# A change to a kernel

A Trainium2 kernel in raw Bass. Each change is traced through the code before it is run; then its result is given, and at the end why.

## The inputs

From the reference program:

~~~python
kernel_name = 'mk_vit_tower_cls_d1_tok_img256_r4_8f4661'
~~~

The reference program's inputs, by name, type and shape:

~~~text
x: float32 [2, 64, 64, 64]
cls_tok: float32 [1, 1, 64]
L0_tok_bases: float32 [64, 3]
L0_tok_W_spline: float32 [64, 192]
L0_tok_b_spline: float32 [64]
L0_tok_W_base: float32 [64, 64]
L0_tok_b_base: float32 [64]
L0_attn_w_qkv: float32 [192, 64]
L0_attn_w_proj: float32 [64, 64]
L0_attn_b_proj: float32 [64]
L0_attn_rel_table: float32 [169, 8]
L0_attn_rel_index: int32 [2401]
L0_ffn_Wr: float32 [64, 64]
L0_ffn_br: float32 [64]
L0_ffn_W1: float32 [64, 64, 128]
L0_ffn_b1: float32 [64, 128]
L0_ffn_W2: float32 [64, 128, 64]
L0_ffn_b2: float32 [64, 64]
~~~

## The kernel

This version passes the check below. Parts that the changes do not touch are left out, as marked.

~~~python
import struct
from contextlib import ExitStack
import concourse.bass as bass
from concourse import mybir
ALU = mybir.AluOpType
ACT = mybir.ActivationFunctionType
AX = mybir.AxisListType
F32 = mybir.dt.float32
BF16 = mybir.dt.bfloat16
I32 = mybir.dt.int32
U32 = mybir.dt.uint32
RMAX = bass.bass_isa.ReduceOp.max
P = 128
C = 64
H = 8
HD = C // H
NB = 3
B = 2
PATCHES = 64 * 64
N = PATCHES + 1
TQ = 114
CT = 4
CH = TQ * CT
NCH = 9
NT = NCH * CT
NP = NCH * CH
LASTX = PATCHES - (NCH - 1) * CH
QT = 33
# ... lines 29 to 34 stand in the diff
WS2 = 49
WIN0 = PATCHES - WS2
TABLE = 169
WIN_COLS = -(-WS2 * WS2 // P)
PARTS = 3
SROWS = PARTS * PARTS * HD
STACK = SROWS + PARTS
EPS = 1e-5
TWO_ONES = struct.unpack('<f', struct.pack('<I', 0x3F803F80))[0]
SLOTS = 2
COLUMN_GROUP = 32
HEAD_AT = 16
VW = HEAD_AT + HD + 1
EXPERTS = 64
TOP = 2
# ... lines 50 to 64 left out
def vit_layer(nc, ins, out):
    ctx = ExitStack()
    with ctx:
        def keep(name, shape, dt=F32):
            return ctx.enter_context(nc.sbuf_tensor(name, shape, dt))
# ... lines 70 to 75 left out
        t["window"] = keep("window", [WS2, H, WS2])
        t["qk_parts"] = dram("qk_parts", (B, PARTS, P, NP), BF16)
        t["v_rows"] = dram("v_rows", (B, NP, C))
# ... lines 79 to 87 left out
        t["voided"] = nc.alloc_semaphore("voided")
        t["packed"] = nc.alloc_semaphore("packed_w")
        with ExitStack() as stacks:
            def pairs(name, shape, dt=F32):
                return [[stacks.enter_context(nc.sbuf_tensor(f"{name}{u}{p}", shape, dt)) for p in range(2)] for u in range(SLOTS)]
            t["q_stack"] = pairs("q_stack", [STACK, NP], BF16)
            t["k_stack"] = pairs("k_stack", [STACK, KW], BF16)
            t["v_head"] = pairs("v_head", [P, KB, VW])
            t["v_cls"] = [stacks.enter_context(nc.sbuf_tensor(f"v_cls{u}", [P, VW], F32)) for u in range(SLOTS)]
            t["win_head"] = pairs("win_head", [WS2, P])
# ... lines 98 to 104 stand in the diff
            attend(nc, ins, t)
        t["at_f"] = keep("at_f", [P, B * NT, TOP])
        t["slots"] = keep("slots", [P, B * NT, TOP], I32)
        t["rows"] = keep("rows", [P, B * NT, TOP], I32)
        t["gates"] = keep("gates", [P, B * NT, TOP])
        t["ids"] = keep("ids", [P, EXPERTS])
        t["moved"] = keep("moved", [P, EXPERTS])
        t["blocks"] = dram("blocks", (2, BLOCKS), I32)
# ... lines 113 to 118 stand in the diff
        ctx.enter_context(nc.cleanup_on_exit())
        def sb(name, shape, dt=F32):
            return ctx.enter_context(nc.sbuf_tensor(name, shape, dt))
        def ps(name, shape, dt=F32):
            return ctx.enter_context(nc.psum_tensor(name, shape, dt))
        def sem(name):
            return nc.alloc_semaphore(name)
# ... lines 126 to 132 stand in the diff
        qkv_raw = sb("qkv_raw", [C, 3, C])
        proj_raw = sb("proj_raw", [C, C])
        mixT = sb("mixT", [P, 2, C])
        qkvT = sb("qkvT", [C, 3 * C])
        bases = sb("bases", [P, NB])
        slope = sb("slope", [P, 2])
        bias_spline = sb("bias_spline", [P, C])
        bias_base = sb("bias_base", [P, C])
        bias_e = sb("bias_e", [P, C])
# ... lines 142 to 147 left out
        x2 = sb("x2", [P, B, PATCHES])
# ... lines 149 to 168 left out
        win_raw = sb("win_raw", [WS2, WS2, H])
# ... lines 170 to 173 left out
        cls_set, gather_set = sem("cls_set"), sem("gather_set")
# ... lines 175 to 183 left out
        w_in, ident, turned, turned_out, consts = (sem(n) for n in ("w_in", "ident", "turned", "turned_out", "consts"))
        packed = sem("packed")
        x_in = pair("x_in")
        feat_done, silu_done, mixed, h_done = pair("feat_done"), pair("silu_done"), pair("mixed"), pair("h_done")
        sum_done, mean_done, centre_done, square_done = (pair(n) for n in ("sum_done", "mean_done", "centre_done", "square_done"))
        var_done, eps_done, rstd_done, norm_done = (pair(n) for n in ("var_done", "eps_done", "rstd_done", "norm_done"))
        xnT_ps, xnT_done, qk_ps, v_ps, n_ps = (pair(n) for n in ("xnT_ps", "xnT_done", "qk_ps", "v_ps", "n_ps"))
        qk_done, qksq_done, v_done, qn_done, kn_done = (pair(n) for n in ("qk_done", "qksq_done", "v_done", "qn_done", "kn_done"))
        hi_done, rest1_done, mid_done, rest2_done, parts_done = (pair(n) for n in ("hi_done", "rest1_done", "mid_done", "rest2_done", "parts_done"))
        parts_out, v_out = pair("parts_out"), pair("v_out")
        padded, cls_in, held, packed_raw = (
# ... lines 195 to 201 stand in the diff
        cls_row = ins["cls_tok"].rearrange("a b c -> (a b) c")
        LOADS = 9
        TURNS = 6
        CLS_ROW = PATCHES - (NT - 1) * TQ
        block = ctx.enter_context(nc.Block())
        def chunks(eng, body):
            with eng.Fori(0, NCH - 1) as c:
                body(c, CH)
            body(NCH - 1, LASTX)
        def patches(c):
            return LASTX if isinstance(c, int) and c == NCH - 1 else CH
        def pipelined(eng, start, turn, tail):
            start()
            turn(0)
            with eng.Fori(1, NCH - 3) as c:
# ... lines 217 to 220 left out
        def is_first(c):
            return isinstance(c, int) and c == 0
        def has_features(c):
            return not isinstance(c, int) or c + 2 < NCH
        @block.sync
        def _(sp):
# ... lines 227 to 238 left out
            for b in range(B):
                load_x(b, slice(0, 2 * CH))
# ... lines 241 to 244 left out
            for b in range(B):
                load_x(b, slice(2 * CH, PATCHES))
            with nc.allow_non_contiguous_dma(reason="a table of 169 x 8, once"):
                load(table[:], ins["L0_attn_rel_table"].rearrange("r h -> h r"))
            sp.dma_start(b2_in[:], ins["L0_ffn_b2"]).then_inc(b2_loaded, 16)
# ... lines 250 to 252 left out
            def store(c, n):
                for b in range(B):
                    sp.wait_ge(parts_done[b], after(c))
                    sp.sem_inc(held, 1)
                    sp.dma_start(t["qk_parts"][b][:, :, bass.ds(c * CH, CH)].rearrange("s p n -> p s n"),
# ... lines 258 to 260 left out
                    sp.dma_start(t["v_rows"][b][bass.ds(c * CH, CH), :].rearrange("(i p) e -> p i e", p=TQ),
# ... lines 262 to 264 left out
                    sp.dma_start(t["q_squares"][b * H:b * H + H, bass.ds(c * CH, CH)], qn[:, b]).then_inc(qn_out[b], 16)
# ... lines 266 to 269 left out
            sp.dma_start(win_raw[:].rearrange("n m h -> n (m h)"),
                         t["window_rows"][0:WS2 * WS2, :].rearrange("(n m) h -> n (m h)", m=WS2)).then_inc(window_in, 16)
            chunks(sp, store)
            sp.wait_ge(kmax_done, B)
            for b in range(B):
                sp.dma_start(t["head_tops"][0:1, b * H:b * H + H].rearrange("a h -> h a"), kmax[:, b:b + 1]).then_inc(tops_out, 16)
            sp.wait_ge(table_done, 1)
            for b in range(B):
                sp.dma_start(t["head_tops"][1:2, b * H:b * H + H].rearrange("a h -> h a"), table_max[:]).then_inc(tops_out, 16)
            for b in range(B):
                sp.wait_ge(parts_out[b], 16 * (NCH + 1))
# ... lines 281 to 287 stand in the diff
        def _(pool):
            for b in range(B):
                for s in (eps_done, rstd_done):
                    pool.sem_inc(s[b], 1)
            nc.gpsimd.memset(identity[:], 0.0).then_inc(ident, 1)
            pool.wait_ge(ident, 1)
            nc.gpsimd.affine_select(out=identity[:], in_=identity[:], compare_op=ALU.not_equal, fill=1.0, base=0,
                                    pattern=[[-1, P]], channel_multiplier=1).then_inc(ident, 1)
# ... lines 296 to 298 left out
            whole = WS2 * WS2 // WIN_COLS
            index = ins["L0_attn_rel_index"]
            pool.dma_start(win_index[0:whole, :], index[0:whole * WIN_COLS].rearrange("(p r) -> p r", r=WIN_COLS)).then_inc(index_in, 16)
            pool.dma_start(win_index[whole:whole + 1, 0:WS2 * WS2 - whole * WIN_COLS],
                           index[whole * WIN_COLS:WS2 * WS2].rearrange("(p r) -> p r", p=1)).then_inc(index_in, 16)
            pool.wait_ge(index_in, 32)
            for r in range(WIN_COLS):
                nc.gpsimd.indirect_dma_start(out=win_bias[:, r, :], out_offset=None, in_=ins["L0_attn_rel_table"],
                                             in_offset=bass.IndirectOffsetOnAxis(ap=win_index[:, r:r + 1], axis=0)).then_inc(gathered, 16)
            cls_all, gather = t["cls_all"], t["gather"]
            nc.gpsimd.memset(cls_all[:], 0.0).then_inc(cls_set, 1)
            pool.wait_ge(cls_set, 1)
            nc.gpsimd.affine_select(out=cls_all[:].rearrange("p b j w -> p (b j) w"), in_=cls_all[:].rearrange("p b j w -> p (b j) w"),
                                    compare_op=ALU.not_equal, fill=1.0, base=HD,
                                    pattern=[[0, B * H // 2], [-1, VW]], channel_multiplier=HEAD_AT).then_inc(cls_set, 1)
# ... lines 314 to 322 left out
            nc.gpsimd.affine_select(out=heads_f[:], in_=heads_f[:], compare_op=ALU.is_ge, fill=0.0, base=0,
                                    pattern=[[-C, 2], [-HD, H]], channel_multiplier=1).then_inc(consts, 1)
            pool.wait_ge(consts, 3)
            nc.gpsimd.affine_select(out=heads_f[:], in_=heads_f[:], compare_op=ALU.is_ge, fill=0.0, base=HD - 1,
                                    pattern=[[C, 2], [HD, H]], channel_multiplier=-1).then_inc(consts, 1)
# ... lines 328 to 338 left out
            def prepare(c):
                blocks = t["slot_x"][bass.ds(c * VOIDS + VOID, VOIDS)]
                pool.dma_start(blocks.rearrange("k p c -> p k c"), void[:].rearrange("p (k c) -> p k c", c=C)).then_inc(voided, 16)
                pool.dma_start(packs[bass.ds(c * each, each), B1_ROW:P, 0:HID].rearrange("e r c -> r e c"),
                               void[0:P - B1_ROW, 0:each * HID].rearrange("r (e c) -> r e c", c=HID)).then_inc(voided, 16)
                for columns, rows, name in ((slice(0, HID), slice(0, C), "L0_ffn_W1"), (slice(HID, PACK), slice(0, P), "L0_ffn_W2")):
                    pool.dma_start(packs[bass.ds(c * each, each), rows, columns], ins[name][bass.ds(c * each, each)]).then_inc(packed_w, 16)
            pool.wait_ge(void_set, 1)
            with pool.Fori(0, NCH - 1) as c:
# ... lines 348 to 352 left out
            pool.wait_ge(b2_split, 4)
# ... lines 354 to 356 left out
        def _(act):
# ... lines 358 to 361 left out
            def features(c):
                n = patches(c)
                for b in range(B):
                    act.wait_ge(x_in[b], 32 if isinstance(c, int) and c < 2 else 64)
# ... lines 366 to 368 left out
                    for f in range(2):
                        last = nc.scalar.activation(feat[:, b, f, 0:n], x2[:, b, bass.ds(c * CH, n)], ACT.Sigmoid,
# ... lines 371 to 414 left out
        def _(dve):
# ... lines 416 to 422 left out
            nc.vector.memset(void[:], 0.0).then_inc(void_set, 1)
# ... lines 424 to 432 left out
            nc.vector.memset(qscale[0:C, :], float(HD) ** -0.5).then_inc(packed, 1)
# ... lines 434 to 444 left out
            def silu(c):
                n = patches(c)
                for b in range(B):
                    dve.wait_ge(feat_done[b], after(c))
                    nc.vector.tensor_tensor(feat[C:P, b, 1, 0:n], feat[C:P, b, 1, 0:n], x2[C:P, b, bass.ds(c * CH, n)],
                                            ALU.mult).then_inc(silu_done[b], 1)
            def tokens(b, c):
# ... lines 452 to 455 left out
                dst = h[0:TQ, bass.ds(tile, full), :]
# ... lines 457 to 464 left out
                tok = h[0:TQ, bass.ds(tile, CT), :]
# ... lines 466 to 486 left out
                dve.wait_ge(hi_done[b], after(c))
                nc.vector.tensor_tensor(rest1[:, b], qk[:, b], qkp[:, b, 0], ALU.subtract).then_inc(rest1_done[b], 1)
                dve.wait_ge(rest1_done[b], after(c))
                nc.vector.tensor_copy(qkp[:, b, 1], rest1[:, b]).then_inc(mid_done[b], 1)
                dve.wait_ge(mid_done[b], after(c))
                nc.vector.tensor_tensor(qkp[:, b, 2], rest1[:, b], qkp[:, b, 1], ALU.subtract).then_inc(parts_done[b], 1)
            def longest(c):
                for b in range(B):
# ... lines 495 to 513 stand in the diff
                dve.wait_ge(b2_split, 1)
                nc.vector.tensor_tensor(b2_rest[:], b2_in[:], b2_parts[:, 0], ALU.subtract).then_inc(b2_split, 1)
                dve.wait_ge(b2_split, 2)
                nc.vector.tensor_copy(b2_parts[:, 1], b2_rest[:]).then_inc(b2_split, 1)
                dve.wait_ge(b2_split, 3)
                nc.vector.tensor_tensor(b2_parts[:, 2], b2_rest[:], b2_parts[:, 1], ALU.subtract).then_inc(b2_split, 1)
            def start():
                silu(0)
                for b in range(B):
# ... lines 523 to 525 left out
                silu(1)
            def turn(c):
                if not is_first(c):
                    longest(c - 1)
                for b in range(B):
                    tokens(b, c + 1)
                normalise(0, c + 1)
                split(0, c)
                normalise(1, c + 1)
# ... lines 535 to 547 stand in the diff
            pipelined(dve, start, turn, tail)
            for b in range(B):
                dve.wait_ge(kn_done[b], after(NCH - 1))
                nc.vector.tensor_reduce(kmax[:, b:b + 1], kn[:, b], AX.X, ALU.max).then_inc(kmax_done, 1)
            nc.vector.tensor_scalar(table_max[:], table_max[:], 0.0, None, ALU.max).then_inc(table_done, 1)
            dve.wait_ge(window_in, 16)
            nc.vector.tensor_copy(window[:], win_raw[:].rearrange("n m h -> n h m")).then_inc(table_done, 1)
        @block.tensor
        def _(pe):
# ... lines 557 to 625 left out
            pipelined(pe, start, turn, tail)
def load_stack(sp, t, b, head, q_stack, k_stack, key0, done):
    parts = t["qk_parts"][b] if isinstance(b, int) else t["qk_parts"][bass.ds(b, 1)].rearrange("a s r n -> (a s) r n")
    for j in range(PARTS):
        rows = slice(j * PARTS * HD, (j + 1) * PARTS * HD)
        of_q = parts[j:j + 1, bass.ds(head * HD, HD), :].to_broadcast([PARTS, HD, NP])
        sp.dma_start(q_stack[rows, 0:NP], of_q).then_inc(done, 16)
        of_k = parts[:, bass.ds(head * HD + C, HD), :]
        sp.dma_start(k_stack[rows, key0:key0 + N], of_k[:, :, 0:N]).then_inc(done, 16)
# ... lines 635 to 640 stand in the diff
        ctx.enter_context(nc.cleanup_on_exit())
        def sb(name, shape, dt=F32):
            return ctx.enter_context(nc.sbuf_tensor(name, shape, dt))
        def sem(name):
            return nc.alloc_semaphore(name)
        COLS = B * H * NP // P
        shift = sb("shift", [P, COLS])
        k_top = sb("k_top", [P, 1])
        k_scale = sb("k_scale", [P, 1])
# ... lines 650 to 655 left out
        parts = sb("s_parts", [P, PARTS, COLS], BF16)
        q_stack = sb("m_q_stack", [SROWS, QT * P], BF16)
        k_stack = sb("m_k_stack", [SROWS, NP], BF16)
        row_top = sb("row_top", [P, NCH])
        row_tops = sb("row_tops", [P, QT])
        place = sb("place", [WS2, P])
        ps_s = ctx.enter_context(nc.psum_tensor("ps_s", [P, PARTS, 512], F32))
        loaded, scaled, rooted, raised, top_done, top_shared, wide_done, flagged = (sem(n) for n in (
            "loaded", "scaled", "rooted", "raised", "top_done", "top_shared", "wide_done", "flagged"))
# ... lines 665 to 671 stand in the diff
        WINDOW_TILE = (WIN0 + WS2) // P - 1
        block = ctx.enter_context(nc.Block())
        @block.sync
        def _(sp):
            sp.dma_start(shift[:], t["q_squares"].rearrange("g (s n) -> (g s) n", n=COLS)).then_inc(loaded, 16)
            per = P // (B * H)
            for n, dst in enumerate((k_top, bias_top)):
# ... lines 679 to 684 stand in the diff
                sp.sem_inc(head_out, 16)
                sp.wait_ge(prepared, 1)
                with sp.Fori(0, B) as b:
                    with sp.Fori(0, H) as n:
                        sp.wait_ge(tile_done, (b * H + n) * QT + 1)
                        sp.sem_inc(held, 1)
                        load_stack(sp, t, b, n, q_stack, k_stack, 0, stack_in)
                        sp.wait_ge(tile_done, (b * H + n) * QT + QT + 1)
                        sp.sem_inc(held, 1)
                        with nc.allow_non_contiguous_dma(reason="4097 maxima of a head"):
                            sp.dma_start(t["row_max"][bass.ds(b * H + n, 1), :].rearrange("a (i p) -> p (a i)", p=P),
                                         row_tops[:]).then_inc(head_out, 16)
                sp.wait_ge(head_out, 16 * B * H + 16)
                sp.dma_start(shift[:], t["row_max"][:, 0:NP].rearrange("g (s n) -> g s n", n=COLS)).then_inc(max_in, 16)
            with sp.Else():
                sp.sem_inc(held, 1)
            sp.wait_ge(split, 4)
            for j in range(PARTS):
                sp.dma_start(t["shift_parts"][:, j, :].rearrange("g (s n) -> g s n", n=COLS), parts[:, j, :]).then_inc(parts_out, 16)
# ... lines 704 to 711 stand in the diff
                                    pattern=[[-1, P]], channel_multiplier=1).then_inc(placed, 1)
# ... lines 713 to 728 stand in the diff
            nc.vector.tensor_scalar(shift[:], shift[:], bias_top[:], None, ALU.add).then_inc(raised, 1)
            dve.wait_ge(raised, 1)
            nc.vector.tensor_reduce(top[:], shift[:], AX.X, ALU.max).then_inc(top_done, 1)
            dve.wait_ge(top_shared, 1)
            nc.vector.tensor_scalar(wide[:], top_all[0:1, :], SAFE, None, ALU.is_gt).then_inc(wide_done, 1)
            dve.wait_ge(wide_done, 1)
            nc.vector.tensor_copy(general[:], wide[:]).then_inc(flagged, 1)
            dve.wait_ge(flagged, 1)
            wide_bound = dve.value_load(general[0:1, 0:1], min_val=0, max_val=1)
            with dve.If(wide_bound > 0):
# ... lines 739 to 741 left out
                with dve.Fori(0, B * H) as n:
                    with dve.Fori(0, QT) as i:
                        dve.wait_ge(tile_done, n * QT + i + 1)
                        for k in range(PIECES):
                            keys = CH if k < PIECES - 1 else N - (PIECES - 1) * CH
# ... lines 747 to 751 left out
                        nc.vector.tensor_reduce(row_tops[:, bass.ds(i, 1)], row_top[:], AX.X, ALU.max).then_inc(tile_done, 1)
                dve.wait_ge(max_in, 16)
                dve.sem_inc(held, 1)
            with dve.Else():
                dve.sem_inc(held, 1)
            nc.vector.tensor_scalar(parts[:, 0, :], shift[:], -1.0, None, ALU.mult).then_inc(split, 1)
            dve.wait_ge(split, 1)
            nc.vector.scalar_tensor_tensor(out=rest1[:], in0=shift[:], scalar=-1.0, in1=parts[:, 0, :], op0=ALU.mult,
                                           op1=ALU.subtract).then_inc(split, 1)
            dve.wait_ge(split, 2)
# ... lines 762 to 767 stand in the diff
            wide_bound = pe.value_load(general[0:1, 0:1], min_val=0, max_val=1)
            with pe.If(wide_bound > 0):
                pe.wait_ge(prepared, 1)
                pe.wait_ge(placed, 2)
                pe.sem_inc(held, 1)
                def tile(n, i, windowed):
                    for k in range(PIECES):
                        keys = CH if k < PIECES - 1 else N - (PIECES - 1) * CH
# ... lines 776 to 778 left out
                        last = nc.tensor.matmul(ps_s[:, k % BANKS, 0:keys], q_stack[:, bass.ds(i * P, P)],
                                                k_stack[:, k * CH:k * CH + keys], start=True, stop=not over)
                        if over:
                            at = WIN0 - k * CH
                            last = nc.tensor.matmul(ps_s[:, k % BANKS, at:at + WS2], place[:],
                                                    windowed[0], start=False, stop=True)
                        last.then_inc(piece_done, 1)
                with pe.Fori(0, B) as b:
                    with pe.Fori(0, H) as hd:
# ... lines 788 to 790 left out
                        with pe.Fori(0, WINDOW_TILE) as i:
                            tile(n, i, None)
                        bias = t["window"][:, bass.ds(hd, 1), :].rearrange("n a m -> n (a m)")
# ... lines 794 to 797 left out
def attend(nc, ins, t):
    ctx = ExitStack()
    with ctx:
        ctx.enter_context(nc.cleanup_on_exit())
        def sb(name, shape, dt=F32):
            return ctx.enter_context(nc.sbuf_tensor(name, shape, dt))
        def sem(name):
            return nc.alloc_semaphore(name)
        def pair(name):
            return [sem(f"{name}{n}") for n in range(2)]
        GROUPS = 2 * NG
        PAIRS = B * H // 2
        PER_IMAGE = H // 2 // SLOTS
        W = COLUMN_GROUP
        RING = 4
# ... lines 813 to 816 left out
        q_stack, k_stack, v_head, v_cls, win_head = (t[k] for k in ("q_stack", "k_stack", "v_head", "v_cls", "win_head"))
# ... lines 818 to 821 left out
        identity, attn, v_all, cls_all, gather = (t[k] for k in ("identity", "attn", "v_all", "cls_all", "gather"))
        ps_s = ctx.enter_context(nc.psum_tensor("ps_scores", [P, 2, KG, 512], F32))
        ps_o = ctx.enter_context(nc.psum_tensor("ps_out", [P, 2, 512], F32))
        v_in, stack_in, v_ready = t["v_in"], t["stack_in"], pair("v_ready")
        scored, exped, valued = sem("scored"), sem("exped"), sem("valued")
        parts_ready, turned, split, inverted, normed = (pair(n) for n in (
            "parts_ready", "o_turned", "o_split", "o_inverted", "normed"))
        cleared = sem("cleared")
        a_held = sem("a_held")
        LOADS = 16 * 2 * (2 * PARTS + 1)
        STAGED = 5
        PAIR_GROUPS = NCH * GROUPS
        TURNS = PAIRS // SLOTS
        START = PAIR_GROUPS + RING
# ... lines 836 to 839 left out
        def _(sp):
            def load_pair(b, j, u):
                sp.wait_ge(scored, (((b * PER_IMAGE + j) * SLOTS + u) - 1) * PAIR_GROUPS + START)
                sp.sem_inc(a_held, 1)
                for p in range(2):
                    load_stack(sp, t, b, j * 2 * SLOTS + 2 * u + p, q_stack[u][p], k_stack[u][p], KEY0, stack_in[u])
                for p in range(2):
                    load_shift(sp, t, b, j * 2 * SLOTS + 2 * u + p, q_stack[u][p], stack_in[u])
            for p in range(2):
# ... lines 849 to 854 stand in the diff
                        load_pair(b, j, u)
            sp.wait_ge(t["voided"], 16 * (2 * (NCH - 1) + 1))
# ... lines 857 to 879 stand in the diff
            with act.Fori(0, PAIRS * NCH) as k:
                for g in range(GROUPS):
                    act.wait_ge(scored, k * GROUPS + g + 1 + START)
                    act.wait_ge(valued, k * GROUPS + g - back[g] + 1 + START)
                    banks = KG if g != NG - 1 else KB % KG
                    nc.scalar.activation(probs[:, ring_at[g], 0:banks], ps_s[:, g % 2, 0:banks, 0:CH], ACT.Exp).then_inc(exped, 1)
        @block.vector
        def _(dve):
# ... lines 888 to 891 left out
            def finish(b, j, u, r, w):
                bank = (u + w) % 2
                turn_no = b * PER_IMAGE + j
                m = dve.snap(bank_turn(turn_no, u, r, w))
                dve.wait_ge(valued, (turn_no * SLOTS * NCH + u * NCH + r * 2 + w + 1) * GROUPS + START)
# ... lines 897 to 904 left out
                sums = ps_o[0:TQ, bank, 0:CT * W].rearrange("q (i p d) -> q i p d", p=2, d=HEAD_AT)
                dve.wait_ge(normed[bank], m + 1)
                nc.vector.reciprocal(inverse[0:TQ, bank], sums[:, :, :, HD:HD + 1]).then_inc(inverted[bank], 1)
                dve.wait_ge(inverted[bank], m + 1)
                dst = attn[0:TQ, bass.ds(b * NT + r * 2 * CT + w * CT, CT), bass.ds(j * (2 * SLOTS * HD) + 2 * u * HD, 2 * HD)]
                nc.vector.tensor_tensor(dst.rearrange("q i (p d) -> q i p d", p=2), sums[:, :, :, 0:HD],
                                        inverse[0:TQ, bank].to_broadcast([TQ, CT, 2, HD]), ALU.mult).then_inc(normed[bank], 1)
            with dve.Fori(0, B) as b:
                with dve.Fori(0, PER_IMAGE) as j:
                    for u in range(SLOTS):
                        with dve.Fori(0, NCH // 2) as r:
# ... lines 916 to 919 left out
        def _(pe):
            pe.sem_inc(exped, AHEAD)
            pe.sem_inc(scored, START)
            pe.sem_inc(valued, START)
            def scores(u, c, g, windowed):
                p, first = g // NG, g % NG * KG
                for s in range(min(KG, KB - first)):
                    over = windowed and first + s == (WIN0 + WS2) // P - 1
                    last = nc.tensor.matmul(ps_s[:, g % 2, s, 0:CH], k_stack[u][p][:, KEY0 + (first + s) * P:KEY0 + (first + s + 1) * P],
                                            q_stack[u][p][:, bass.ds(c * CH, CH)], start=True, stop=not over)
                    if over:
                        at = WIN0 - (NCH - 1) * CH
                        last = nc.tensor.matmul(ps_s[:, g % 2, s, at:at + WS2], win_head[u][p][:], identity[0:WS2, 0:WS2],
                                                start=False, stop=True)
                if g == GROUPS - 1:
                    for head, columns in enumerate((slice(CLS_COL, CLS_COL + 2), slice(0, CLS_COL + 1, CLS_COL))):
                        last = nc.tensor.matmul(ps_s[0:2, g % 2, KB % KG, 0:CH], k_stack[u][head][:, columns],
                                                q_stack[u][head][:, bass.ds(c * CH, CH)], start=head == 0, stop=head == 1)
                last.then_inc(scored, 1)
            def values(u, bank, g):
                p, first = g // NG, g % NG * KG
                for s in range(min(KG, KB - first)):
                    kb = first + s
                    at = W * (kb % 4)
                    last = nc.tensor.matmul(ps_o[at:at + VW, bank, 0:CH], v_head[u][p][:, kb, :], probs[:, ring_at[g], s],
                                            start=p == 0 and kb < 4, stop=p == 1 and kb > KB - 4)
                if g == GROUPS - 1:
                    last = nc.tensor.matmul(ps_o[0:VW, bank, 0:CH], v_cls[u][:], probs[:, ring_at[g], KB % KG], start=False, stop=True)
                last.then_inc(valued, 1)
            def turn(bank):
                for i in range(CT):
                    for part in range(PARTS):
                        last = nc.tensor.matmul(ps_o[0:TQ, bank, W * i:W * i + W], o_parts[:, bank, part, TQ * i:TQ * i + TQ],
                                                gather[:], start=part == 0, stop=part == PARTS - 1)
                last.then_inc(turned[bank], 1)
            def body(turn_no, u, r, w, last_pair):
                k = (turn_no * SLOTS + u) * NCH + r * 2 + w
                bank, m = (u + w) % 2, bank_turn(turn_no, u, r, w)
                ends = isinstance(r, int)
# ... lines 959 to 974 left out
            def head_pair(turn_no, u, last_pair=False):
                pe.wait_ge(v_ready[u], (turn_no + 1) * STAGED)
                pe.sem_inc(a_held, 1)
                with pe.Fori(0, NCH // 2) as r:
# ... lines 979 to 985 left out
            with pe.Fori(0, TURNS - 1) as turn_no:
# ... lines 987 to 992 left out
def tile_sems(sem, names):
    return [[sem(f"{n}{s}") for s in range(2)] for n in names]
def route(nc, ins, t):
    ctx = ExitStack()
    with ctx:
        ctx.enter_context(nc.cleanup_on_exit())
        def sb(name, shape, dt=F32):
            return ctx.enter_context(nc.sbuf_tensor(name, shape, dt))
        def ps(name, shape, dt=F32):
            return ctx.enter_context(nc.psum_tensor(name, shape, dt))
        def sem(name):
            return nc.alloc_semaphore(name)
# ... lines 1005 to 1007 left out
        R = slice(0, TQ)
# ... lines 1009 to 1029 left out
        either = sb("either", [P, 2, CT, EXPERTS], BF16)
# ... lines 1031 to 1042 left out
        count = sb("count", [P, EXPERTS])
# ... lines 1044 to 1062 left out
        TOTALS = slice(CT * EXPERTS, (CT + 1) * EXPERTS)
        w_in, consts, held, rows_set = sem("r_w_in"), sem("r_consts"), sem("r_held"), sem("rows_set")
        staged, aT_ps, aT_done, p_ps, h_done, sum_done, mean_done, centre_done, square_done, var_done = tile_sems(sem, (
            "staged", "aT_ps", "aT_done", "p_ps", "r_h_done", "r_sum_done", "r_mean_done", "r_centre_done", "r_square_done",
            "r_var_done"))
        eps_done, rstd_done, norm_done, xT_ps, xT_done, l_ps, logits_done, best_found, best_done = tile_sems(sem, (
            "r_eps_done", "r_rstd_done", "r_norm_done", "xT_ps", "xT_done", "l_ps", "logits_done", "best_found", "best_done"))
        at_done, chosen_done, either_done, kept, ranked, full_done, product_done, slot_found, slot_done, send_ready, slot_kept = tile_sems(
            sem, ("at_done", "chosen_done", "either_done", "kept", "ranked", "full_done", "product_done", "slot_found", "slot_done",
                  "send_ready", "slot_kept"))
        scattered = [sem(f"scattered{s}") for s in range(2)]
        start_done = sem("start_done")
        step, ends_done, gap_done, weight_done, blocks_out, nothing_set, tails_out = (
            sem(n) for n in ("step", "ends_done", "gap_done", "weight_done", "blocks_out", "nothing_set", "tails_out"))
        block = ctx.enter_context(nc.Block())
        def chunk(i, s):
            return bass.ds((i * 2 + s) * CT, CT) if not isinstance(i, int) else slice((i * 2 + s) * CT, (i * 2 + s + 1) * CT)
        def turns(eng, body):
            body(0)
            with eng.Fori(1, TURNS - 1) as i:
                body(i)
            body(TURNS - 1)
        def write_tails(eng, experts):
# ... lines 1086 to 1089 left out
            for e in experts:
                end = eng.value_load(ends_i[0:1, e:e + 1], min_val=0, max_val=VOID * P - P)
                eng.dma_start(flat[bass.ds(end, P)], nothing[:]).then_inc(tails_out, 16)
# ... lines 1093 to 1105 left out
        def _(pool):
# ... lines 1107 to 1118 left out
            def send(i, s):
# ... lines 1120 to 1122 left out
                for x in range(CT):
                    for k in range(TOP):
                        nc.gpsimd.indirect_dma_start(
                            out=flat, out_offset=bass.IndirectOffsetOnAxis(ap=slot_i[R, s, x, k:k + 1], axis=0),
                            in_=sent[R, s, x, :], in_offset=None).then_inc(scattered[s], 16)
            def body(i):
# ... lines 1129 to 1134 left out
                if not (isinstance(i, int) and i == 0):
# ... lines 1136 to 1143 left out
        def _(act):
# ... lines 1145 to 1148 left out
            def stage(i, s):
                act.wait_ge(aT_ps[s], before(i))
                nc.scalar.copy(attn_c[R, s], attn[R, chunk(i, s), :]).then_inc(staged[s], 1)
# ... lines 1152 to 1161 left out
            for s in range(2):
                stage(0, s)
            for s in range(2):
                turned(0, s)
            def body(i):
                first, last = (isinstance(i, int) and i == n for n in (0, TURNS - 1))
                if not last:
                    for s in range(2):
                        stage(i + 1, s)
# ... lines 1171 to 1200 left out
        def _(dve):
# ... lines 1202 to 1234 left out
            def body(i):
# ... lines 1236 to 1254 left out
                if not (isinstance(i, int) and i == 0):
# ... lines 1256 to 1296 left out
            then(nc.vector.tensor_tensor(count[R], start[R], first_slot[R], ALU.subtract))
            then(nc.vector.tensor_scalar(count[R], count[R], float(P - 1), None, ALU.add))
            then(nc.vector.tensor_copy(count_i[R, 0], count[R]))
# ... lines 1300 to 1307 left out
            H2 = slice(0, BLOCKS // 2)
# ... lines 1309 to 1330 left out
        def _(pe):
# ... lines 1332 to 1355 left out
            def body(i):
# ... lines 1357 to 1371 left out
                if not (isinstance(i, int) and i == TURNS - 1):
                    project(i + 1)
                for s in range(2):
                    pe.wait_ge(either_done[s], after(i))
                    if not (isinstance(i, int) and i == 0):
# ... lines 1377 to 1388 left out
def run_experts(nc, ins, t):
    ctx = ExitStack()
    with ctx:
        ctx.enter_context(nc.cleanup_on_exit())
        def sb(name, shape, dt=F32):
            return ctx.enter_context(nc.sbuf_tensor(name, shape, dt))
        def ps(name, shape, dt=F32):
            return ctx.enter_context(nc.psum_tensor(name, shape, dt))
        def sem(name):
            return nc.alloc_semaphore(name)
        G = 4
        SLOTS = 4
# ... lines 1401 to 1413 left out
        row_in, ones_done, held = (sem(n) for n in ("row_in", "ones_done", "e_held"))
        x_in = [sem(f"e_x_in{s}") for s in range(SLOTS)]
        pack_in = [sem(f"pack_in{s}") for s in range(SLOTS)]
        y_out = [sem(f"y_out{s}") for s in range(2)]
        xT_ps, xT_done, h_ps, h_done, y_ps, y_done = (sem(n) for n in ("e_xT_ps", "e_xT_done", "h_ps", "e_h_done", "y_ps", "y_done"))
# ... lines 1419 to 1427 left out
        matched, taken, moved = sem("matched"), sem("taken"), sem("moved_done")
        row_steps = sem("row_steps")
# ... lines 1430 to 1438 left out
        def _(pool):
            pool.wait_ge(row_in, 16)
            pool.sem_inc(held, 1)
            def weights(i):
                for s in range(SLOTS):
                    pool.wait_ge(y_ps, made(i, s - SLOTS))
                    pool.sem_inc(held, 1)
                    for x in range(G):
                        expert = pool.value_load(block_row[0:1, 0, bass.ds((i * SLOTS + s) * G + x, 1)], min_val=0, max_val=EXPERTS - 1)
                        pool.dma_start(pack[:, s, x], t["weights"][bass.ds(expert, 1)].rearrange("a p n -> p (a n)")).then_inc(pack_in[s], 16)
            with pool.Fori(0, TURNS - 1) as i:
# ... lines 1450 to 1453 left out
        def _(sp):
# ... lines 1455 to 1459 left out
            def rows(i):
                for s in range(SLOTS):
                    sp.wait_ge(xT_ps, made(i, s - SLOTS))
                    sp.sem_inc(held, 1)
                    for x in range(G):
                        place = sp.value_load(block_row[0:1, 1, bass.ds((i * SLOTS + s) * G + x, 1)], min_val=0, max_val=VOID + BLOCKS - 1)
                        sp.dma_start(xs[:, s, x], t["slot_x"][bass.ds(place, 1)].rearrange("a p c -> p (a c)")).then_inc(x_in[s], 16)
            with sp.Fori(0, TURNS - 1) as i:
# ... lines 1468 to 1475 left out
        def _(act):
# ... lines 1477 to 1482 left out
            def outputs(i, y):
# ... lines 1484 to 1487 left out
                act.dma_start(t["slot_y"][:, bass.ds((i * SLOTS + y) * G, G), :], ys[:, y % 2]).then_inc(y_out[y % 2], 16)
# ... lines 1489 to 1498 left out
            with act.Fori(0, TURNS - 2) as i:
# ... lines 1500 to 1505 left out
        def _(dve):
            dve.sem_inc(h_done, FIRST)
            R = slice(0, TQ)
# ... lines 1509 to 1515 left out
            with dve.Fori(0, MOVE_TURNS) as i:
                for g in range(SLOTS):
# ... lines 1518 to 1520 left out
                    nc.vector.tensor_tensor(is_its[R], t["ids"][R].unsqueeze(1).to_broadcast(whole),
                                            at_flat[:, bass.ds(n * PIECE, PIECE)].unsqueeze(2).to_broadcast(whole), ALU.is_equal).then_inc(matched, 1)
# ... lines 1523 to 1526 left out
                    nc.vector.tensor_reduce(moves[R, bass.ds(n * PIECE, PIECE)], its_move[R], AX.X, ALU.add).then_inc(moved, 1)
            with dve.Fori(MOVE_TURNS, TURNS - 1) as i:
# ... lines 1529 to 1548 left out
        def _(pe):
# ... lines 1550 to 1589 left out
            with pe.Fori(0, TURNS - 2) as i:
# ... lines 1591 to 1595 left out
def combine(nc, t, out):
    ctx = ExitStack()
    with ctx:
        ctx.enter_context(nc.cleanup_on_exit())
        def sb(name, shape, dt=F32):
            return ctx.enter_context(nc.sbuf_tensor(name, shape, dt))
        def sem(name):
            return nc.alloc_semaphore(name)
        TILES = B * NT
        CHUNKS = TILES // CT
        got = sb("got", [P, TILES, TOP, C])
        part = sb("part", [P, CHUNKS, TOP, CT, C])
        h, gates = t["h"], t["gates"]
        got_in = [sem(f"got_in{n}") for n in range(CHUNKS)]
        scaled, summed, h_ready, stored = (sem(n) for n in ("c_scaled", "c_summed", "h_ready", "stored"))
        CLS_ROW = PATCHES - (NT - 1) * TQ
        block = ctx.enter_context(nc.Block())
        @block.gpsimd
        def _(pool):
            rows_y = t["slot_y"].rearrange("p k c -> (p k) c")
            for i in range(TILES):
                for k in range(TOP):
                    nc.gpsimd.indirect_dma_start(
                        out=got[0:TQ, i, k, :], out_offset=None, in_=rows_y,
                        in_offset=bass.IndirectOffsetOnAxis(ap=t["rows"][0:TQ, i, k:k + 1], axis=0)).then_inc(got_in[i // CT], 16)
        @block.vector
        def _(dve):
            for n in range(CHUNKS):
                dve.wait_ge(got_in[n], 16 * TOP * CT)
                for k in range(TOP):
                    nc.vector.tensor_tensor(part[0:TQ, n, k], got[0:TQ, n * CT:n * CT + CT, k, :],
                                            gates[0:TQ, n * CT:n * CT + CT, k:k + 1].to_broadcast([TQ, CT, C]), ALU.mult).then_inc(scaled, 1)
                dve.wait_ge(scaled, 2 * n + 2)
                nc.vector.tensor_tensor(part[0:TQ, n, 0], part[0:TQ, n, 0], part[0:TQ, n, 1], ALU.add).then_inc(summed, 1)
                dve.wait_ge(summed, n + 1)
                tok = h[0:TQ, n * CT:n * CT + CT, :]
                nc.vector.tensor_tensor(tok, tok, part[0:TQ, n, 0], ALU.add).then_inc(h_ready, 1)
        @block.sync
        def _(sp):
            stores = 0
            for n in range(CHUNKS):
                b, c = divmod(n, NCH)
# ... lines 1638 to 1643 left out
                if full < CT:
                    sp.dma_start(out[b, at + full * TQ:N, :], h[0:CLS_ROW, n * CT + full, :]).then_inc(stored, 16)
# ... lines 1646 to 1651 left out
def kernel(**inputs):
# ... lines 1653 to 1661 left out
    out = nc.dram_tensor("out_tokens", (B, N, C), F32, kind="ExternalOutput").ap()
# ... lines 1663 to 1665 left out
~~~

## The check

Each version is built for the chip and then run in the instruction-level simulator with its race detector on. The run must end, and the outputs must be finite and agree with the reference within bounds. A version can fail by a data race, a semaphore race, a deadlock, NaN or inf, wrong values, a read of memory that it has not written, or a refusal by the build. The simulator fills memory that was never written with NaN and refuses most reads of bytes that still belong to an earlier tile.

## Change 1, to the kernel above

~~~diff
--- before.py
+++ after.py
@@ -29,6 +29,7 @@
 KB = PATCHES // P
 KG = 3
 NG = -(-KB // KG)
+V_PARTS = 4
 KEY0 = 8
 CLS_COL = KEY0 + PATCHES
 KW = KEY0 + CLS_COL
@@ -98,7 +99,7 @@
             t["cls_all"] = stacks.enter_context(nc.sbuf_tensor("cls_all", [2, B, H // 2, VW], F32))
             t["gather"] = stacks.enter_context(nc.sbuf_tensor("gather", [P, COLUMN_GROUP], BF16))
             t["stack_in"] = [nc.alloc_semaphore(f"stack_in{u}") for u in range(SLOTS)]
-            t["v_in"] = nc.alloc_semaphore("v_in")
+            t["v_in"] = [nc.alloc_semaphore(f"v_in{b}") for b in range(B)]
             embed_and_project(nc, ins, t)
             t["v_all"] = stacks.enter_context(nc.sbuf_tensor("v_all", [P, B, KB, C], F32))
             settle_shifts(nc, ins, t)
@@ -113,6 +114,20 @@
         route(nc, ins, t)
         run_experts(nc, ins, t)
         combine(nc, t, out)
+def prepare_stack(nc, dve, t, n, zeros_set, count):
+    u, p = divmod(n, 2)
+    k_stack, v_head = t["k_stack"][u][p], t["v_head"][u][p]
+    nc.vector.memset(k_stack[:, 0:KEY0], 0.0)
+    nc.vector.memset(k_stack[:, CLS_COL:KW], 0.0)
+    nc.vector.memset(v_head[:], 0.0).then_inc(zeros_set, 1)
+    nc.vector.memset(k_stack[C:STACK, KEY0:CLS_COL].bitcast(F32), TWO_ONES)
+    if p == 0:
+        nc.vector.memset(t["v_cls"][u][:], 0.0)
+    nc.vector.memset(t["win_head"][u][p][:], 0.0)
+    dve.wait_ge(zeros_set, count)
+    nc.vector.memset(k_stack[C:STACK, CLS_COL:CLS_COL + 1], 1.0)
+    ones = slice(p * HEAD_AT + HD, p * HEAD_AT + HD + 1)
+    nc.vector.memset(v_head[:, :, ones], 1.0)
 def embed_and_project(nc, ins, t):
     ctx = ExitStack()
     with ctx:
@@ -126,7 +141,6 @@
         def pair(name):
             return [sem(f"{name}{b}") for b in range(B)]
         h, identity, wprojT, window = (t[k] for k in ("h", "identity", "wprojT", "window"))
-        k_stack, v_head, v_cls, win_head = (t[k] for k in ("k_stack", "v_head", "v_cls", "win_head"))
         spl_raw = sb("spl_raw", [C, C, NB])
         base_raw = sb("base_raw", [C, C])
         mix_raw = sb("mix_raw", [C, 2, 2, C])
@@ -195,7 +209,7 @@
             sem(n) for n in ("padded", "cls_in", "held", "packed_raw"))
         kmax_done, table_done, tops_out = (sem(n) for n in ("kmax_done", "table_done", "tops_out"))
         qn_out = pair("qn_out")
-        zeros_set, attn_set, void_set, b2_loaded, b2_split = (sem(n) for n in ("zeros_set", "attn_set", "void_set", "b2_loaded", "b2_split"))
+        zeros_set, void_set, b2_loaded, b2_split = (sem(n) for n in ("zeros_set", "void_set", "b2_loaded", "b2_split"))
         index_clear, index_in, gathered, rows_out, window_in = (
             sem(n) for n in ("index_clear", "index_in", "gathered", "rows_out", "window_in"))
         xflat = ins["x"].rearrange("b c a w -> b c (a w)")
@@ -281,7 +295,6 @@
                 sp.wait_ge(v_out[b], 16 * (NCH + 1))
                 sp.wait_ge(qn_out[b], 16 * (NCH + 1))
             sp.wait_ge(tops_out, 16 * 2 * B)
-            sp.wait_ge(attn_set, 4 * SLOTS)
             sp.wait_ge(cls_set, 2)
             sp.wait_ge(gather_set, 6)
         @block.gpsimd
@@ -495,19 +508,6 @@
                     dve.wait_ge(n_ps[b], after(c))
                     dve.sem_inc(held, 1)
                     nc.vector.tensor_reduce(kn[:, b, bass.ds(c, 1)], ps_n[K_ROW:K_ROW + H, b, 0:CH], AX.X, ALU.max).then_inc(kn_done[b], 1)
-            def prepare_stack(n):
-                u, p = divmod(n, 2)
-                nc.vector.memset(k_stack[u][p][:, 0:KEY0], 0.0)
-                nc.vector.memset(k_stack[u][p][:, CLS_COL:KW], 0.0)
-                nc.vector.memset(v_head[u][p][:], 0.0).then_inc(zeros_set, 1)
-                nc.vector.memset(k_stack[u][p][C:STACK, KEY0:CLS_COL].bitcast(F32), TWO_ONES)
-                if p == 0:
-                    nc.vector.memset(v_cls[u][:], 0.0)
-                nc.vector.memset(win_head[u][p][:], 0.0).then_inc(attn_set, 1)
-                dve.wait_ge(zeros_set, n + 1)
-                nc.vector.memset(k_stack[u][p][C:STACK, CLS_COL:CLS_COL + 1], 1.0)
-                ones = slice(p * HEAD_AT + HD, p * HEAD_AT + HD + 1)
-                nc.vector.memset(v_head[u][p][:, :, ones], 1.0).then_inc(attn_set, 1)
             def split_b2():
                 dve.wait_ge(b2_loaded, 16)
                 nc.vector.tensor_copy(b2_parts[:, 0], b2_in[:]).then_inc(b2_split, 1)
@@ -535,13 +535,12 @@
                 if has_features(c):
                     silu(c + 2)
                 split(1, c)
-                if isinstance(c, int):
-                    prepare_stack({0: 0, NCH - 3: 1, NCH - 2: 2}[c])
+                if isinstance(c, int) and c < NCH - 2:
+                    prepare_stack(nc, dve, t, 0 if c == 0 else 1, zeros_set, c // (NCH - 3) + 1)
                 if is_first(c):
                     split_b2()
             def tail():
                 longest(NCH - 2)
-                prepare_stack(3)
                 for b in range(B):
                     split(b, NCH - 1)
                 longest(NCH - 1)
@@ -635,6 +634,15 @@
 def load_shift(sp, t, b, head, q_stack, done):
     of_shift = t["shift_parts"][bass.ds(b * H + head, 1)].rearrange("a s n -> (a s) n")
     sp.dma_start(q_stack[SROWS:STACK, 0:NP], of_shift).then_inc(done, 16)
+def load_values(sp, t, b):
+    v_rows = t["v_rows"][b]
+    part = KB // V_PARTS
+    for n in range(V_PARTS):
+        sp.dma_start(t["v_all"][:, b, n * part:(n + 1) * part, :],
+                     v_rows[n * part * P:(n + 1) * part * P].rearrange("(k p) e -> p k e", p=P)).then_inc(t["v_in"][b], 16)
+    for p in range(2):
+        sp.dma_start(t["cls_all"][p:p + 1, b, :, p * HEAD_AT:p * HEAD_AT + HD],
+                     v_rows[PATCHES:N].rearrange("a (j s d) -> a j s d", s=2, d=HD)[:, :, p, :]).then_inc(t["v_in"][b], 16)
 def settle_shifts(nc, ins, t):
     ctx = ExitStack()
     with ctx:
@@ -665,7 +673,7 @@
         split, parts_out = sem("split"), sem("s_parts_out")
         prepared, placed, stack_in, piece_done, piece_read, tile_done, head_out, max_in = (sem(n) for n in (
             "prepared", "placed", "m_stack_in", "piece_done", "piece_read", "tile_done", "head_out", "max_in"))
-        held = sem("s_held")
+        held, zeros_set = sem("s_held"), sem("s_zeros_set")
         PIECES = NCH
         BANKS = 3
         PER_HEAD = QT * PIECES
@@ -679,6 +687,7 @@
                 sp.dma_start(dst[:], t["head_tops"][n].unsqueeze(1).unsqueeze(2).to_broadcast([B * H, per, 1])).then_inc(loaded, 16)
             for p in range(2):
                 load_stack(sp, t, 0, p, t["q_stack"][0][p], t["k_stack"][0][p], KEY0, t["stack_in"][0])
+            load_values(sp, t, 0)
             sp.wait_ge(flagged, 1)
             wide_bound = sp.value_load(general[0:1, 0:1], min_val=0, max_val=1)
             with sp.If(wide_bound > 0):
@@ -704,8 +713,6 @@
             sp.wait_ge(parts_out, 16 * PARTS)
         @block.gpsimd
         def _(pool):
-            for b in range(B):
-                pool.dma_start(t["v_all"][:, b], t["v_rows"][b, 0:PATCHES].rearrange("(k p) e -> p k e", p=P)).then_inc(t["v_in"], 16)
             nc.gpsimd.memset(place[:], 0.0).then_inc(placed, 1)
             pool.wait_ge(placed, 1)
             nc.gpsimd.affine_select(out=place[:], in_=place[:], compare_op=ALU.not_equal, fill=1.0, base=P - WS2,
@@ -713,16 +720,13 @@
             pool.wait_ge(placed, 2)
             pool.wait_ge(top_done, 1)
             nc.gpsimd.partition_all_reduce(top_all[:], top[:], P, RMAX).then_inc(top_shared, 1)
-            for b in range(B):
-                for p in range(2):
-                    pool.dma_start(t["cls_all"][p:p + 1, b, :, p * HEAD_AT:p * HEAD_AT + HD],
-                                   t["v_rows"][b, PATCHES:N].rearrange("a (j s d) -> a j s d", s=2, d=HD)[:, :, p, :]).then_inc(t["v_in"], 16)
         @block.scalar
         def _(act):
             act.wait_ge(scaled, 1)
             nc.scalar.activation(shift[:], shift[:], ACT.Sqrt, scale=k_scale[:]).then_inc(rooted, 1)
         @block.vector
         def _(dve):
+            prepare_stack(nc, dve, t, 2, zeros_set, 1)
             dve.wait_ge(loaded, 48)
             nc.vector.tensor_scalar(k_scale[:], k_top[:], 1.03, None, ALU.mult).then_inc(scaled, 1)
             dve.wait_ge(rooted, 1)
@@ -762,6 +766,7 @@
             nc.vector.tensor_copy(parts[:, 1, :], rest1[:]).then_inc(split, 1)
             dve.wait_ge(split, 3)
             nc.vector.tensor_tensor(parts[:, 2, :], rest1[:], parts[:, 1, :], ALU.subtract).then_inc(split, 1)
+            prepare_stack(nc, dve, t, 3, zeros_set, 2)
         @block.tensor
         def _(pe):
             pe.wait_ge(flagged, 1)
@@ -849,6 +854,7 @@
                 load_shift(sp, t, 0, p, q_stack[0][p], stack_in[0])
             for u in range(1, SLOTS):
                 load_pair(0, 0, u)
+            load_values(sp, t, 1)
             for b in range(B):
                 with sp.Fori(1 if b == 0 else 0, PER_IMAGE) as j:
                     for u in range(SLOTS):
@@ -857,23 +863,25 @@
             sp.wait_ge(t["packed"], 16 * (2 * (NCH - 1) + 2))
         @block.gpsimd
         def _(pool):
-            pool.wait_ge(v_in, 16 * 3 * B)
-            pool.sem_inc(a_held, 1)
-            with pool.Fori(0, B) as b:
+            def stage(b, j, u):
+                pool.wait_ge(valued, (((b * PER_IMAGE + j) * SLOTS + u) - 1) * PAIR_GROUPS + START)
+                pool.sem_inc(a_held, 1)
+                nc.gpsimd.tensor_copy(v_cls[u][0:2], cls_all[:, b, bass.ds(j * SLOTS + u, 1), :].rearrange("p c w -> p (c w)")
+                                      ).then_inc(v_ready[u], 1)
+                for p in range(2):
+                    head = j * 2 * SLOTS + 2 * u + p
+                    nc.gpsimd.tensor_copy(v_head[u][p][:, :, p * HEAD_AT:p * HEAD_AT + HD],
+                                          v_all[:, b, :, bass.ds(head * HD, HD)]
+                                          ).then_inc(v_ready[u], 1)
+                    nc.gpsimd.tensor_copy(win_head[u][p][:, P - WS2:P],
+                                          t["window"][:, bass.ds(head, 1), :].rearrange("n a m -> n (a m)")
+                                          ).then_inc(v_ready[u], 1)
+            for b in range(B):
+                pool.wait_ge(v_in[b], 16 * (V_PARTS + 2))
+                pool.sem_inc(a_held, 1)
                 with pool.Fori(0, PER_IMAGE) as j:
                     for u in range(SLOTS):
-                        pool.wait_ge(valued, (((b * PER_IMAGE + j) * SLOTS + u) - 1) * PAIR_GROUPS + START)
-                        pool.sem_inc(a_held, 1)
-                        nc.gpsimd.tensor_copy(v_cls[u][0:2], cls_all[:, bass.ds(b, 1), bass.ds(j * SLOTS + u, 1), :].rearrange("p a c w -> p (a c w)")
-                                              ).then_inc(v_ready[u], 1)
-                        for p in range(2):
-                            head = j * 2 * SLOTS + 2 * u + p
-                            nc.gpsimd.tensor_copy(v_head[u][p][:, :, p * HEAD_AT:p * HEAD_AT + HD],
-                                                  v_all[:, bass.ds(b, 1), :, bass.ds(head * HD, HD)].rearrange("p a k e -> p (a k) e")
-                                                  ).then_inc(v_ready[u], 1)
-                            nc.gpsimd.tensor_copy(win_head[u][p][:, P - WS2:P],
-                                                  t["window"][:, bass.ds(head, 1), :].rearrange("n a m -> n (a m)")
-                                                  ).then_inc(v_ready[u], 1)
+                        stage(b, j, u)
         @block.scalar
         def _(act):
             nc.scalar.preload_act_table(ACT.Exp)
~~~

### Trace

1. The diff, in its order.
 - `V_PARTS = 4` is new.
 - `t["v_in"]` becomes a list of two semaphores.
 - `prepare_stack` moves to module level. It loses `attn_set` and takes `zeros_set` and a count.
 - The unpack of `k_stack, v_head, v_cls, win_head` leaves `embed_and_project`. So do `attn_set` and the wait `sp.wait_ge(attn_set, 4 * SLOTS)`.
 - The calls for n = 2 and 3 leave the embed DVE stream.
 - `load_values` is new, six DMAs per image.
 - `settle_shifts` gains `s_zeros_set`, `load_values(sp, t, 0)` and `prepare_stack` for 2 (start of DVE) and 3 (end of DVE). It loses the Pool DMAs into `v_all` and `cls_all`.
 - `attend` gains `load_values(sp, t, 1)` on sync. Its Pool loop over b is now Python, with one `v_in[b]` wait per image.

2. Counts of `zeros_set`. In embed the call is guarded by `isinstance(c, int) and c < NCH - 2`, with NCH = 9. The integer turns are 0, 6 and 7, as the old dict showed. At c = 0 the index is 0 and the count is 0 // 6 + 1 = 1. At c = 6 the index is 1 and the count is 2. Turn 7 is skipped. Each call makes one increment, on the `v_head` memset, so both waits are met exactly. In settle the fresh semaphore goes 1 then 2 for n = 2 and 3. No wait lacks its increment.

3. Names. `prepare_stack` uses `t["k_stack"][u][p]`, `t["v_head"]`, `t["v_cls"]`, `t["win_head"]`, all set before `embed_and_project`. n = 2 is u = 1, p = 0 and also clears `v_cls[1]`; n = 3 is u = 1, p = 1. All four stacks are therefore still prepared. The constants and the start partition 64 of the memsets are unchanged.

4. Removing `attn_set`: are the slot 0 memsets finished before sync's DMA into `k_stack[0][p]` in settle? That DMA covers rows 0 to 71, columns 8 to 4104, and the memset of rows 64 to 74 overlaps it. The last memsets carry no increment. Sync still executes `sp.wait_ge(kmax_done, B)`; those reductions come after `prepare_stack` 0 and 1 on DVE. The Trainium skill calls the VectorE queue strict FIFO, and an earlier instruction precedes the increments of later ones in that stream. The function itself relies on the same fact: the zero memset at `CLS_COL` has no increment and is covered by the `v_head` memset's. The last embed call is at turn 6, well before `kmax`. Slot 0 is ordered.

5. Inside `prepare_stack`: `TWO_ONES` fills columns 8 to 4103, and the later 1.0 goes to column 4104, which the wait orders after its zero fill. The ones column of `v_head` also follows the waited zero fill. The `v_cls` and `win_head` memsets touch nothing else in the function.

6. Slot 1, n = 2. It stands first in the settle DVE stream, ahead of `top_done`, `flagged` and `split`. Sync waits for `split` at 4 and Pool for `top_done`, so both engines that touch slot 1 in attend are behind it. These memsets do not overlap settle's own loads, which go to `q_stack[0]` and `k_stack[0]`.

7. Slot 1, n = 3. It follows the fourth `split` increment, so no printed semaphore wait covers its tail: `k_stack[1][1]` ones, `win_head`, the `v_head` ones column. In attend sync loads `k_stack[1][1]` once `scored` reaches START, which PE gives at once, and Pool writes `v_head[1][1]` and `win_head[1][1]` once `valued` reaches START. Does anything order these? The end of settle's `nc.Block()` does. Evidence on what that end does comes from the passing code. The embed DVE stream ends with `tensor_copy(window[:], win_raw...)` raising `table_done` to 2, while the printed sync stream waits for 1 only. `win_raw` is then released. Also `sp.wait_ge(gather_set, 6)` sits on sync though PE reads `gather`, which suggests that the end of a block joins the engines. The all-engine barrier is described as a drain plus wait, and the Trainium skill says a drain waits for the engine to go fully idle. Under that joining, n = 3 is complete before attend starts. Sync's DMAs are not drained, which fits the explicit DMA waits. This is the place of most doubt, as the block's own code is not printed.

8. `load_values` shapes. part = 32 // 4 = 8. For n = 0 rows 0 to 1023 go to blocks 0 to 7, for n = 3 rows 3072 to 4095 to blocks 24 to 31: `[128, 8, 64]` on both sides. The cls row 4096 becomes `[1, 4, 8]` after choosing s = p, and the destination `cls_all[p:p + 1, b, :, 16p:16p + 8]` is `[1, 4, 8]`. The old Pool DMA wrote the same bytes.

9. Who writes the sources? `v_rows` is stored in embed, and sync waits for `v_out` on both images before leaving. `cls_all` is initialised by Pool in embed, and `sp.wait_ge(cls_set, 2)` remains, on the very engine that now issues the DMAs. `v_all` is allocated after embed returns, so its space is free by then.

10. `v_in[b]` totals: 4 + 2 = 6 DMAs, 96, against `16 * (V_PARTS + 2)` = 96. The Trainium skill warns that shared partial counts tell nothing; here the wait asks for the full total. The image 0 increments may arrive across the block boundary, but the semaphore belongs to the outer function, as `stack_in` does.

11. Image 1 loads overlap image 0 staging: sync writes `v_all[:, 1]` and `cls_all[:, 1]` while Pool reads `v_all[:, 0]` and `cls_all[:, 0]`. With b a Python integer these are disjoint. Pool reads image 1 only after `v_in[1]` reaches 96.

12. Pool staging. `stage` makes 1 + 2 * 2 = 5 increments of `v_ready[u]`, equal to STAGED. The wait for b = 1, j = 0, u = 0 is on pair 3, that is 3 * PAIR_GROUPS + START, as before. Int plus register is already formed in `load_pair`. `v_all[:, b, :, ds]` is `[128, 32, 8]`, matching `v_head`. GpSimd touches SBUF only.

13. Deadlock: sync's new DMAs have no wait of their own, and `load_pair(0, 0, 1)` before them needs only START. Pool's wait for `v_in[1]` comes after image 0 staging, and sync issues those loads before its pair loop. No cycle appears.

14. Weighing: counts, shapes and producers agree. The riskiest access is sync's load into `k_stack[1][1]` after `prepare_stack` 3, closed by the joining end of settle's `nc.Block()`. A data race there is the remaining alternative. The forecast is a pass.

Verdict before the run: it passes the check (chance of passing: 82 in 100).

### Result

The version passed the check.

## Why change 1 passed

A near version failed with a semaphore race:

~~~text
SemaphoreRace: SP (I-1938) increments semaphore 104:v_in from 48 to 64 and is not ordered after Pool (I-2168)'s wait for it >= 48, which can be met by SP (I-1439) (incremented it to 32), SP (I-1440) (incremented it to 48) and also by SP (I-1440) (incremented it to 48) and this update: on hardware the wait may pass after either.
~~~

From that version to this one:

~~~diff
--- before.py
+++ after.py
@@ -30,4 +30,5 @@
 KG = 3
 NG = -(-KB // KG)
+V_PARTS = 4
 KEY0 = 8
 CLS_COL = KEY0 + PATCHES
@@ -99,5 +100,5 @@
             t["gather"] = stacks.enter_context(nc.sbuf_tensor("gather", [P, COLUMN_GROUP], BF16))
             t["stack_in"] = [nc.alloc_semaphore(f"stack_in{u}") for u in range(SLOTS)]
-            t["v_in"] = nc.alloc_semaphore("v_in")
+            t["v_in"] = [nc.alloc_semaphore(f"v_in{b}") for b in range(B)]
             embed_and_project(nc, ins, t)
             t["v_all"] = stacks.enter_context(nc.sbuf_tensor("v_all", [P, B, KB, C], F32))
@@ -636,8 +637,11 @@
 def load_values(sp, t, b):
     v_rows = t["v_rows"][b]
-    sp.dma_start(t["v_all"][:, b], v_rows[0:PATCHES].rearrange("(k p) e -> p k e", p=P)).then_inc(t["v_in"], 16)
+    part = KB // V_PARTS
+    for n in range(V_PARTS):
+        sp.dma_start(t["v_all"][:, b, n * part:(n + 1) * part, :],
+                     v_rows[n * part * P:(n + 1) * part * P].rearrange("(k p) e -> p k e", p=P)).then_inc(t["v_in"][b], 16)
     for p in range(2):
         sp.dma_start(t["cls_all"][p:p + 1, b, :, p * HEAD_AT:p * HEAD_AT + HD],
-                     v_rows[PATCHES:N].rearrange("a (j s d) -> a j s d", s=2, d=HD)[:, :, p, :]).then_inc(t["v_in"], 16)
+                     v_rows[PATCHES:N].rearrange("a (j s d) -> a j s d", s=2, d=HD)[:, :, p, :]).then_inc(t["v_in"][b], 16)
 def settle_shifts(nc, ins, t):
     ctx = ExitStack()
@@ -873,10 +877,7 @@
                                           t["window"][:, bass.ds(head, 1), :].rearrange("n a m -> n (a m)")
                                           ).then_inc(v_ready[u], 1)
-            pool.wait_ge(v_in, 16 * 3)
-            pool.sem_inc(a_held, 1)
             for b in range(B):
-                if b:
-                    pool.wait_ge(v_in, 16 * 3 * B)
-                    pool.sem_inc(a_held, 1)
+                pool.wait_ge(v_in[b], 16 * (V_PARTS + 2))
+                pool.sem_inc(a_held, 1)
                 with pool.Fori(0, PER_IMAGE) as j:
                     for u in range(SLOTS):
~~~

The place most easily broken is the wait that releases Pool to read `v_all` and `cls_all`. `load_values` now runs twice on sync, once in `settle_shifts` for image 0 and once in `attend` for image 1, and the second run may overlap Pool's wait for the first. What keeps it right is one semaphore per image: `t["v_in"] = [nc.alloc_semaphore(f"v_in{b}") for b in range(B)]`, with `.then_inc(t["v_in"][b], 16)` on all 4 + 2 DMAs and `pool.wait_ge(v_in[b], 16 * (V_PARTS + 2))`, 96 of 96.

The near version had a single `v_in` and waited for `16 * 3`. Its message says SP I-1938 raises `v_in` from 48 to 64, unordered after Pool's wait for 48, which that update could also meet. I-1938 is likely the first image 1 load. The rule behind the message: an increment that a wait did not count, and that could also meet the wait in place of a counted one, must be ordered after the wait or after the increments that the wait counted; it races when it is ordered after neither. The DMA page gives the hardware ground: with two DMAs in flight on one semaphore, the later one's early engine completions can fill the count. Splitting the load by `V_PARTS` is not what cures this; the per-image semaphore is.

The trace in hindsight. Step 10 decided it: six increments, 96 against 96, on a semaphore of its own image; step 11 adds that the images' bytes are disjoint. Recounted, the numbers of steps 2, 8, 10 and 12 hold. Step 6 is false in "both engines that touch slot 1 in attend are behind it": PE also reads `k_stack[u][p]` there, so three engines touch it; the ordering argument is unharmed, since printed PE waits for `flagged`, which DVE raises later. Its account of settle's loads is also incomplete: settle loads `v_all`, `cls_all`, `shift`, the tops and its own `m_q_stack` and `m_k_stack` as well, but none of these is slot 1.
Step 7 rests on a guess about the end of `nc.Block()`, whose code is not printed. The pass shows that the checker finds `prepare_stack` 3 ordered before the slot 1 loads; it settles nothing about the chip. Step 12 needs none of the left-out lines: STAGED, START and PAIR_GROUPS are printed.

To carry over. When loads for a later image are moved so that they may overlap the wait for an earlier image's loads, check that each increment of the later ones is ordered after that wait or after the increments it counts; if not, give each image its own semaphore and wait for its full total.
